# A change to a kernel

A Trainium2 kernel in raw Bass. Each change is traced through the code before it is run; then its result is given, and at the end why.

## The inputs

From the reference program:

~~~python
kernel_name = 'mk_adaln_ffn_d4_seqx_r4_2518c5'
~~~

The reference program's inputs, by name, type and shape:

~~~text
x: float32 [4, 512, 512]
fside_BxSxS_0: float32 [4, 512, 512]
cond_512: float32 [4, 128]
L0_cond_w: float32 [512]
L0_cond_u: float32 [512]
L0_ffn_w1: float32 [2048, 512]
L0_ffn_b1: float32 [2048]
L0_ffn_ln_g: float32 [2048]
L0_ffn_ln_b: float32 [2048]
L0_ffn_w2: float32 [512, 2048]
L0_ffn_b2: float32 [512]
L1_cond_w: float32 [512]
L1_cond_u: float32 [512]
L1_ffn_w_up: float32 [1024, 512]
L1_ffn_w_down: float32 [512, 1024]
L2_cond_w: float32 [512]
L2_cond_u: float32 [512]
L2_ffn_W_gate: float32 [8, 512]
L2_ffn_w_gate_proj: float32 [8, 512, 256]
L2_ffn_w_up_proj: float32 [8, 512, 256]
L2_ffn_w_down_proj: float32 [8, 256, 512]
L3_cond_w: float32 [512]
L3_cond_u: float32 [512]
L3_ffn_SU_ug: float32 [512]
L3_ffn_SU_dp: float32 [2048]
L3_ffn_Wscale_ug: float32 [4096]
L3_ffn_Wscale_dp: float32 [512]
L3_ffn_W_up: float32 [2048, 512]
L3_ffn_W_gate: float32 [2048, 512]
L3_ffn_W_down: float32 [512, 2048]
~~~

## The kernel

This version passes the check below. Parts that the changes do not touch are left out, as marked.

~~~python
from contextlib import ExitStack
import concourse.bass as bass
from concourse import mybir
F32 = mybir.dt.float32
F32R = mybir.dt.float32r
BF16 = mybir.dt.bfloat16
U32 = mybir.dt.uint32
ALU = mybir.AluOpType
ACT = mybir.ActivationFunctionType
AXIS = mybir.AxisListType
ds = bass.ds
P = 128
LAYERS = 4
BATCH, TIME, CH = 4, 512, 512
TOK = BATCH * TIME
CT = CH // P
TILES = TOK // P
TPB = TIME // P
UNITS = CT * BATCH
FF0, FF1, FF3 = 2048, 1024, 2048
# ... lines 21 to 29 left out
EXP_LN_TABLES = "natural_log_exp_and_others"
BACK = 3
class Event:
    def __init__(self, sem, step, per=1):
        self.sem, self.step, self.per, self.base = sem, step, per, 0
    def after(self, i):
        return i * (self.step // self.per) + (self.base + self.step)
def pipeline(eng, schedule, n, unroll=2, back=BACK, peel=0):
    schedule = [entry if len(entry) == 3 else entry + (1,) for entry in schedule]
    deepest = max(lag for _, lag, _ in schedule)
    back *= max(every for _, _, every in schedule)
    lead = -(-max(deepest + back, peel) // unroll) * unroll
    bodies = (n - lead) // unroll
    def step(j, base, u, peeled):
        for op, lag, every in schedule:
            if (u - lag) % every or peeled and not 0 <= j - lag < n:
                continue
            if every == 1:
                op(j - lag, (u - lag) % unroll)
            else:
                number = (u - lag) // every
                op(base(every) + number, number % (unroll // every))
    for j in range(lead):
        step(j, lambda every: 0, j, True)
    if bodies > 0:
        with eng.Fori(0, bodies) as r:
            for u in range(unroll):
                step(r * unroll + (lead + u), lambda every: r * (unroll // every) + lead // every, u, False)
    for j in range(lead + max(bodies, 0) * unroll, n + deepest):
        step(j, lambda every: 0, j, True)
class Core:
    def __init__(self, nc, ctx):
        self.nc, self.ctx, self.events, self.retired = nc, ctx, {}, []
# ... lines 63 to 74 left out
    def dma_event(self, name, tiles=1, slots=2):
        return [self.event(f"{name}{s}", 16, slots * tiles) for s in range(slots)]
    def sb(self, scope, name, shape, dtype):
        return scope.enter_context(self.nc.sbuf_tensor(name, shape, dtype))
    def pair(self, scope, name, shape, dtype):
        return [self.sb(scope, f"{name}{s}", shape, dtype) for s in range(2)]
    def banks(self, scope, name, shape, dtype=F32):
        return scope.enter_context(self.nc.psum_tensor(name, shape, dtype))
# ... lines 83 to 86 left out
def wait_dma(eng, slots, i, slot):
    if isinstance(i, int) and i < 0:
        return
    eng.wait_ge(slots[slot].sem, slots[slot].after(i - slot * slots[slot].per // len(slots)))
def up_to_last(i):
    return min(i, TILES - 1) if isinstance(i, int) else i
# ... lines 93 to 165 left out
class DownTransform:
    def __init__(self, core, scope, src, dst, h, bank, name):
        self.core, self.src, self.dst, self.h, self.bank, self.name = core, src, dst, h, bank, name
        pair = lambda n, dt: core.pair(scope, f"{name}_{n}", [P, CH], dt)
        self.a, self.hi, self.lo, self.out = pair("a", F32), pair("hi", F32R), pair("lo", F32R), pair("out", F32)
        self.loaded, self.stored = core.dma_event(f"{name}_loaded"), core.dma_event(f"{name}_stored")
        self.e = {}
    def E(self, name):
        return self.e.setdefault(name, self.core.event(f"{self.name}_{name}"))
    def on(self, eng, stage):
        return lambda i, slot: stage(eng, i, slot % 2)
# ... lines 177 to 205 left out
        advance(self.e.values(), FF3 // P)
        advance(self.loaded + self.stored, FF3 // P // 2)
class Ternary:
    def __init__(self, core, c, name, raw, parts):
        self.c, self.parts, self.raw = c, parts, raw
        self.loaded = core.dma_event(f"{name}_loaded")
        self.rounded, self.signed = core.event(f"{name}_rounded"), core.event(f"{name}_signed")
    def load(self, eng, i):
        wait(eng, self.signed, i - 2)
        done(eng.dma_start(self.raw[i % 2], self.parts[i][0]), self.loaded[i % 2])
    def round(self, eng, i):
        raw, inv = self.raw[i % 2], self.c["wscale_inv"]
        wait_dma(eng, self.loaded, i, i % 2)
        column = self.parts[i][2]
        done(eng.tensor_scalar(raw, raw, inv[:, column:column + 1], ROUND, ALU.mult, ALU.add), self.rounded)
    def sign(self, eng, i):
        wait(eng, self.rounded, i)
        done(eng.activation(self.parts[i][1], self.raw[i % 2], ACT.Sign, bias=self.c["neg_round"][:, :]),
             self.signed)
    def two_per_step(self, eng, stage):
        def op(i, slot):
            if isinstance(i, int) and 2 * i < len(self.parts):
                stage(eng, 2 * i)
# ... lines 229 to 235 stand in the diff
        self.k_in = core.dma_event(f"wkv{slots}_loaded", slots=slots)
        self.sent = core.dma_event(f"wkv{slots}_stored", slots=slots)
        self.e = {}
        buf = lambda n: [core.sb(scope, f"wkv{layer}_{n}{p}", [P, TIME], F32) for p in range(slots)]
        self.k, self.ek, self.eu, self.ekv = buf("k"), buf("ek"), buf("eu"), buf("ekv")
        self.fd, self.bd, self.fn, self.bn = buf("fd"), buf("bd"), buf("fn"), buf("bn")
    def E(self, name):
        return self.e.setdefault(name, self.core.event(f"wkv_{name}"))
    def on(self, eng, stage):
        return lambda i, slot: stage(eng, i, slot % self.slots)
    def load(self, eng, i, p):
        wait(eng, self.E("num"), i - self.slots)
        done(eng.dma_start(self.k[p][:, :], self.fside[:, ds(i * TIME, TIME)]), self.k_in[p])
    def cap(self, eng, i, p):
        wait_dma(eng, self.k_in, i, p)
        wait(eng, self.E("den"), i - self.slots)
        wait(eng, self.E("scan_d"), i - self.slots)
        wait(eng, self.E("extra_v"), i - self.slots)
        eng.tensor_scalar(self.ek[p][:, :], self.k[p][:, :], 30.0, None, ALU.min)
        done(eng.tensor_scalar(self.eu[p][:, :], self.k[p][:, :], self.u[:, ds(i, 1)], 30.0, ALU.add, ALU.min),
             self.E("capped"))
    def exps(self, eng, i, p):
        if self.gate is None:
            eng.preload_act_table_set(EXP_LN_TABLES)
        wait(eng, self.E("capped"), i)
        eng.activation(self.ek[p][:, :], self.ek[p][:, :], ACT.Exp)
        done(eng.activation(self.eu[p][:, :], self.eu[p][:, :], ACT.Exp), self.E("exps"))
    def products(self, eng, i, p):
        wait(eng, self.E("exps"), i)
        wait(eng, self.E("newton"), i - self.slots)
# ... lines 266 to 274 left out
    def scan_d(self, eng, i, p):
        wait(eng, self.E("exps"), i)
        wait(eng, self.E("ratio"), i - self.slots)
        done(self.scans(eng, i, self.ek[p], self.fd[p], self.bd[p]), self.E("scan_d"))
    def scan_n(self, eng, i, p):
        wait(eng, self.E("ekv"), i)
        wait(eng, self.E("num"), i - self.slots)
        wait_dma(eng, self.sent, i - self.slots, p)
        done(self.scans(eng, i, self.ekv[p], self.fn[p], self.bn[p]), self.E("scan_n"))
    def den(self, eng, i, p):
        fd = self.fd[p][:, :]
        wait(eng, self.E("scan_d"), i)
        done(eng.tensor_tensor(fd, fd, self.bd[p][:, :], ALU.add), self.E("both"))
        wait(eng, self.E("both"), i)
        wait(eng, self.E("extra"), i)
        done(eng.tensor_tensor(fd, fd, self.eu[p][:, :], ALU.add), self.E("den"))
        wait(eng, self.E("den"), i)
        done(eng.tensor_scalar(fd, fd, 1e-8, None, ALU.max), self.E("den_max"))
    def num(self, eng, i, p):
        fn = self.fn[p][:, :]
        wait(eng, self.E("scan_n"), i)
        done(eng.tensor_tensor(fn, fn, self.bn[p][:, :], ALU.add), self.E("both_n"))
        wait(eng, self.E("both_n"), i)
        wait(eng, self.E("extra_v"), i)
# ... lines 299 to 304 stand in the diff
        wait(eng, self.E("ln"), i)
        done(eng.activation(r0, r0, ACT.Exp, scale=-1.0), self.E("recip"))
    def divide(self, eng, i, p):
        fn, bd, r0 = self.fn[p][:, :], self.bd[p][:, :], self.ekv[p][:, :]
        wait(eng, self.E("recip"), i)
        wait(eng, self.E("both"), i)
        done(eng.tensor_tensor(bd, self.fd[p][:, :], r0, ALU.mult), self.E("residual"))
        wait(eng, self.E("residual"), i)
        done(eng.scalar_tensor_tensor(bd, bd, 2.0, r0, ALU.subtract, ALU.mult), self.E("newton"))
        wait(eng, self.E("newton"), i)
        wait(eng, self.E("num"), i)
        done(eng.scalar_tensor_tensor(fn, fn, self.neg_gain[:, ds(i, 1)], bd, ALU.mult, ALU.mult), self.E("ratio"))
    def gated(self, eng, i, p):
        fn = self.fn[p][:, :]
        wait(eng, self.E("ratio"), i)
        done(eng.tensor_tensor(fn, self.gate[:, ds(i * TIME, TIME)], fn, ALU.mult), self.E("gated"))
    def store(self, eng, i, p):
        wait(eng, self.E("ratio") if self.gate is None else self.E("gated"), i)
        done(eng.dma_start(self.out[:, ds(i * TIME, TIME)], self.fn[p][:, :]), self.sent[p])
    def stored(self, eng):
        for p in range(self.slots):
            wait_dma(eng, self.sent, UNITS - self.slots + p, p)
    def finish(self):
        advance(self.e.values(), UNITS)
        advance(self.k_in + self.sent, UNITS // self.slots)
def front(core, c, d, z_out, down_mid):
    nc = core.nc
    SLOTS = 4
    W12, WUD = FF0 // 4, FF1 // 4
# ... lines 334 to 337 left out
    with ExitStack() as s:
        gate = core.sb(s, "gate", [P, CT * TOK], F32)
        w = Wkv(core, s, c, d["fside"], z_out, 0, SLOTS, gate)
# ... lines 341 to 348 left out
        tern = Ternary(core, c, "tern1", staging,
                       [(d["w12"][:, 0, k:k + PART], c["w1t"][:, k:k + PART], 0) for k in range(0, CT * FF0, PART)])
        NP = len(tern.parts)
        block = s.enter_context(nc.Block())
        @block.sync
        def _(eng):
# ... lines 355 to 364 left out
            pipeline(eng, [(w.on(eng, w.load), 0), (load_x, 0), (dt.on(eng, dt.load), 0), (load_raw, 0),
                           (dt.on(eng, dt.store), 1), (w.on(eng, w.store), 3)], UNITS, SLOTS, SLOTS)
            for k in range(NP):
                tern.load(eng, k)
# ... lines 369 to 371 left out
        def _(eng):
# ... lines 373 to 379 left out
            pipeline(eng, [(abs_sum, 1), (dt.on(eng, dt.product), 1)], UNITS, SLOTS, SLOTS)
        @block.scalar
        def _(eng):
            def gates(i, slot):
                if isinstance(i, int) and i == 1:
                    wait(eng, x_in, 0)
                    for k in range(CT):
                        done(eng.activation(gate[:, k * TOK:(k + 1) * TOK], c["x"][:, k, :], ACT.Sigmoid), gate_done)
                    eng.preload_act_table_set(EXP_LN_TABLES)
# ... lines 389 to 392 left out
            pipeline(eng, [(absolute, 0), (w.on(eng, w.exps), 0), (dt.on(eng, dt.high), 0), (gates, 0),
                           (dt.on(eng, dt.evacuate), 1), (w.on(eng, w.recip), 1)], UNITS, SLOTS, SLOTS)
            for k in range(NP):
                tern.sign(eng, k)
        @block.gpsimd
        def _(eng):
# ... lines 399 to 401 left out
            pipeline(eng, [(gated, 3), (w.on(eng, w.products), 0), (w.on(eng, w.num), 1)], UNITS, SLOTS, SLOTS)
        @block.vector
        def _(eng):
            pipeline(eng, [(w.on(eng, w.cap), 0), (w.on(eng, w.scan_n), 1), (dt.on(eng, dt.low), 1),
                           (w.on(eng, w.scan_d), 0), (w.on(eng, w.den), 1), (w.on(eng, w.divide), 2)],
# ... lines 407 to 413 left out
            for k, total in ((0, P * CT * FF0), (2, P * CT * FF1)):
# ... lines 415 to 419 left out
            for k in range(NP):
                tern.round(eng, k)
    w.finish()
    dt.finish()
def layer0(core, c, d, z_in, w, tern):
# ... lines 425 to 428 left out
    FT = FF0 // P
    PEEL = len(tern.parts) // 2
# ... lines 431 to 433 left out
    with ExitStack() as s:
# ... lines 435 to 437 left out
        a, n, qt2 = pair("a", FF0), pair("n", FF0), pair("qt2_", FF0, BF16)
        y = pair("y", CH)
        junk = core.sb(s, "l0_junk", [P, FF0], BF16)
        ss1, m1, rr1, mr1, iv1, c1, dq1 = (col(x) for x in ("ss1", "m1", "rr1", "mr1", "iv1", "c1", "dq1"))
        mean, ss2, rstd, ss3, m3 = (col(x) for x in ("mean", "ss2", "rstd", "ss3", "m3"))
        rr3, mr3, iv3, c3, dq3 = (col(x) for x in ("rr3", "mr3", "iv3", "c3", "dq3"))
        rows = {k: core.sb(s, f"l0_row_{k}", [P, w], F32) for k, w in (("b1", FF0), ("g", FF0), ("b", FF0), ("b2", CH))}
        p_z = core.banks(s, "l0_pz", [P, CH])
        p_t = core.banks(s, "l0_pt", [P, CH])
        p_a = core.banks(s, "l0_pa", [P, FF0])
# ... lines 448 to 454 left out
        def _(eng):
            for k in rows:
                done(eng.dma_start(rows[k][:, :], d[f"l0_{k}"].to_broadcast([P, rows[k].shape[1]])), rows_in)
            def load(i, p):
                wait(eng, E("rows_of_z"), i - 2)
                done(eng.dma_start(t3(z[p][:, :]), z_in.rearrange("p (k t) -> p k t", k=CT)[:, :, ds(i * P, P)]),
                     z_loaded[p])
            pipeline(eng, [(tern.two_per_step(eng, tern.load), 0), (load, 0), (w.on(eng, w.load), 0),
                           (w.on(eng, w.store), 1)], TILES, peel=PEEL)
            w.stored(eng)
        @block.tensor
        def _(eng):
            def rows_of_z(i, p):
# ... lines 468 to 473 left out
                done(last, E("rows_of_z"))
            def cols_of_q1(i, p):
# ... lines 476 to 479 left out
                done(last, E("cols_of_q1"))
            def up(i, p):
# ... lines 482 to 485 left out
                for m in range(FF0 // 512):
                    for k in range(CT):
                        last = eng.matmul(p_a[:, m * 512:(m + 1) * 512], qt1[p][:, k * P:(k + 1) * P],
                                          w1[:, k * FF0 + m * 512:k * FF0 + (m + 1) * 512],
                                          start=(k == 0), stop=(k == CT - 1))
                done(last, E("up"))
            def cols_of_q2(i, p):
                wait(eng, E("qm2"), i)
                wait(eng, E("a"), up_to_last(i + 2))
                for k in range(FT):
                    last = eng.transpose(p_a[:, k * P:(k + 1) * P], n[p][:, k * P:(k + 1) * P], c["ident"][:, :])
                done(last, E("cols_of_q2"))
            def down(i, p):
                wait(eng, E("qt2a"), i)
                wait(eng, E("qt2b"), i)
                wait(eng, E("y"), i - 1)
                wait(eng, tern.signed, W2_PARTS - 1)
                for k in range(FT):
                    last = eng.matmul(p_y[:, :], qt2[p][:, k * P:(k + 1) * P], w2[:, k * CH:(k + 1) * CH],
                                      start=(k == 0), stop=(k == FT - 1))
                done(last, E("down"))
            def cols_of_y(i, p):
                wait(eng, E("y"), i)
                wait(eng, E("x"), i - 1)
# ... lines 510 to 516 stand in the diff
                wait(eng, E("rows_of_z"), i)
                wait(eng, E("rr1_v"), i - 2)
                wait(eng, E("ss2"), i - 1)
                done(eng.activation(junk[:, 0:CH], p_z[:, :], ACT.Square, accum_out=ss1[p][:, :]), E("ss1"))
            def q1_cols(i, p):
                wait(eng, E("cols_of_q1"), i)
                wait(eng, E("up"), i - 2)
                done(eng.activation(qt1[p][:, :], p_t[:, :], ACT.Identity, bias=c["neg_round"][:, :]), E("qt1"))
            def silu(i, p):
                wait(eng, E("a"), i)
                done(eng.activation(a[p][:, :], a[p][:, :], ACT.Silu), E("silu"))
            def gelu(i, p):
                wait(eng, E("silu"), i)
                wait(eng, E("mean"), i - 2)
                done(eng.activation(a[p][:, :], a[p][:, :], ACT.Gelu, accum_out=mean[p][:, :]), E("gelu"))
            def squares2(i, p):
                wait(eng, E("mean"), i)
                wait(eng, E("rstd_v"), i - 2)
                wait(eng, E("ss3"), i - 2)
                wait(eng, E("ss1"), i)
                done(eng.activation(junk[:, :], a[p][:, :], ACT.Square, bias=mean[p][:, :], accum_out=ss2[p][:, :]),
                     E("ss2"))
            def squares3(i, p):
                wait(eng, E("n"), i)
                wait(eng, E("rr3_v"), i - 2)
                wait(eng, E("ss1"), up_to_last(i + 2))
                wait(eng, E("ss2"), up_to_last(i + 1))
                done(eng.activation(junk[:, :], n[p][:, :], ACT.Square, accum_out=ss3[p][:, :]), E("ss3"))
            def q2_cols(i, p):
                wait(eng, E("cols_of_q2"), i)
# ... lines 547 to 554 stand in the diff
                wait(eng, E(name + "_v"), i)
                done(eng.tensor_tensor(out[p][:, :], out[p][:, :], c["minus_half"][:, :], ALU.pow), E(name))
            def rsqrt1(i, p):
                rsqrt(rr1, p, i, "rr1")
            def rsqrt2(i, p):
                rsqrt(rstd, p, i, "rstd")
            def rsqrt3(i, p):
                rsqrt(rr3, p, i, "rr3")
# ... lines 563 to 573 stand in the diff
                wait(eng, E(ready), i)
                wait(eng, E(last_use), i - 2)
                done(eng.tensor_scalar(out[p][:, :], ss[p][:, :], 1.0 / width, EPS, ALU.mult, ALU.add), E(name + "_v"))
            def scales(i, p, m, rr, mr, iv, cc, dq, wscale, tag):
                wait(eng, E("rr" + tag), i)
                wait(eng, E("m" + tag), i)
                done(eng.tensor_tensor(mr[p][:, :], m[p][:, :], rr[p][:, :], ALU.mult), E("mr" + tag))
                wait(eng, E("mr" + tag), i)
                done(eng.tensor_scalar(mr[p][:, :], mr[p][:, :], EPS, 1.0 / 127.0, ALU.max, ALU.mult), E("mc" + tag))
                wait(eng, E("mc" + tag), i)
                done(eng.reciprocal(iv[p][:, :], mr[p][:, :]), E("iv" + tag))
                wait(eng, E("dq_used" + tag), i - 2)
                done(eng.tensor_tensor(dq[p][:, :], mr[p][:, :], wscale, ALU.mult), E("dq" + tag))
                wait(eng, E("iv" + tag), i)
                done(eng.tensor_tensor(cc[p][:, :], iv[p][:, :], rr[p][:, :], ALU.mult), E("c" + tag))
            e["dq_used1"], e["dq_used3"] = E("a"), E("y")
            def max1(i, p):
                wait(eng, E("rows_of_z"), i)
                wait(eng, E("mr1"), i - 2)
                wait(eng, E("ss1"), i)
                done(eng.tensor_reduce(m1[p][:, :], p_z[:, :], AXIS.X, ALU.max, apply_absolute_value=True), E("m1"))
                mean_square(rr1, ss1, CH, i, p, "ss1", "rr1", "c1")
            def quant1(i, p):
                scales(i, p, m1, rr1, mr1, iv1, c1, dq1, c["wscales"][:, 0:1], "1")
                wait(eng, E("c1"), i)
                wait(eng, E("cols_of_q1"), i - 2)
                done(eng.tensor_scalar(qm1[p][:, :], p_z[:, :], c1[p][:, :], ROUND, ALU.mult, ALU.add), E("qm1"))
            def biased(i, p):
                wait(eng, E("up"), i)
                wait(eng, E("dq1"), i)
                wait(eng, E("t"), i - 2)
                done(eng.scalar_tensor_tensor(a[p][:, :], p_a[:, :], dq1[p][:, :], rows["b1"][:, :], ALU.mult, ALU.add),
                     E("a"))
            def negative_mean(i, p):
                wait(eng, E("gelu"), i)
                done(eng.tensor_scalar(mean[p][:, :], mean[p][:, :], -1.0 / FF0, None, ALU.mult), E("mean"))
            def deviation(i, p):
                mean_square(rstd, ss2, FF0, i, p, "ss2", "rstd", "t")
            def centred(i, p):
                wait(eng, E("rstd"), i)
                wait(eng, E("cols_of_q2"), i - 2)
                done(eng.tensor_scalar(n[p][:, :], a[p][:, :], mean[p][:, :], rstd[p][:, :], ALU.add, ALU.mult), E("t"))
            def max3(i, p):
                wait(eng, E("n"), i)
                wait(eng, E("mr3"), i - 2)
                done(eng.tensor_reduce(m3[p][:, :], n[p][:, :], AXIS.X, ALU.max, apply_absolute_value=True), E("m3"))
            def quant2(i, p):
                mean_square(rr3, ss3, FF0, i, p, "ss3", "rr3", "c3")
                scales(i, p, m3, rr3, mr3, iv3, c3, dq3, c["wscales"][:, 1:2], "3")
                wait(eng, E("c3"), i)
                wait(eng, E("ss3"), i)
                done(eng.tensor_scalar(n[p][:, :], n[p][:, :], c3[p][:, :], ROUND, ALU.mult, ALU.add), E("qm2"))
            def q2_cols(i, p):
                wait(eng, E("cols_of_q2"), i)
                wait(eng, E("down"), i - 2)
                done(eng.tensor_scalar(qt2[p][:, FF0 // 2:], p_a[:, FF0 // 2:], -ROUND, None, ALU.add), E("qt2b"))
            def y_out(i, p):
                wait(eng, E("down"), i)
                wait(eng, E("cols_of_y"), i - 2)
                done(eng.scalar_tensor_tensor(y[p][:, :], p_y[:, :], dq3[p][:, :], rows["b2"][:, :], ALU.mult, ALU.add),
                     E("y"))
            def residual(i, p):
# ... lines 636 to 645 stand in the diff
def layer1(core, c, d, ratio, w, down_mid, down_full):
    nc = core.nc
    e = {}
    def E(name):
        return e.setdefault(name, core.event(f"row_{name}"))
    OT = FF1 // P
    r_in = core.dma_event("row_ratio")
    with ExitStack() as s:
        pair = lambda n, w, dt=F32: core.pair(s, f"l1_{n}_", [P, w], dt)
        col = lambda n: core.pair(s, f"l1_{n}_", [P, 1], F32)
        rt, gate, z, zh, zl = pair("rt", CH), pair("gate", CH), pair("z", CH), pair("zh", CH, F32R), pair("zl", CH, F32R)
        qm1, qt1 = pair("qm1_", CH), pair("qt1_", CH, BF16)
        relu, h, hh, hl = pair("relu", FF1), pair("h", FF1), pair("hh", FF1, F32R), pair("hl", FF1, F32R)
        qm2, qt2, y = pair("qm2_", FF1), pair("qt2_", FF1, BF16), pair("y", CH)
        m1, iv1, c1, dq1, ds1 = (col(x) for x in ("m1", "iv1", "c1", "dq1", "ds1"))
        m2, iv2, c2, dq2 = (col(x) for x in ("m2", "iv2", "c2", "dq2"))
        p_z = core.banks(s, "l1_pz", [P, CH])
        p_t = core.banks(s, "l1_pt", [P, CH])
        p_u = core.banks(s, "l1_pu", [P, FF1])
        p_g = core.banks(s, "l1_pg", [P, FF1])
        p_y = core.banks(s, "l1_py", [P, CH])
        p_x = p_t
        p_h = core.banks(s, "l1_ph", [P, CH])
# ... lines 669 to 681 left out
        def _(eng):
# ... lines 683 to 687 left out
            pipeline(eng, [(load, 0), (w.on(eng, w.load), 0), (dt.on(eng, dt.load), 0), (dt.on(eng, dt.store), 1),
                           (w.on(eng, w.store), 1)], TILES)
# ... lines 690 to 692 left out
        def _(eng):
            def hadamard_z(i, p):
# ... lines 695 to 703 left out
                done(last, E("rows_of_z"))
            def cols_of_q1(i, p):
# ... lines 706 to 710 left out
                done(last, E("cols_of_q1"))
            def up(i, p):
# ... lines 713 to 719 left out
                done(last, E("up"))
# ... lines 721 to 731 left out
            def cols_of_q2(i, p):
# ... lines 733 to 736 left out
                done(last, E("cols_of_q2"))
            def down(i, p):
# ... lines 739 to 743 left out
                done(last, E("down"))
            def cols_of_y(i, p):
# ... lines 746 to 750 left out
                done(last, E("cols_of_y"))
            pipeline(eng, [(down, 3), (hadamard_z, 0), (cols_of_q2, 2), (cols_of_q1, 0),
                           (up, 0), (cols_of_y, 3), (dt.on(eng, dt.product), 0), (hadamard_h, 1)], TILES)
        @block.scalar
        def _(eng):
            def split_z(i, p):
                wait(eng, E("z"), i)
                wait(eng, E("rows_of_z"), i - 2)
                wait(eng, E("zl"), i - 2)
                done(eng.activation(zh[p][:, :], z[p][:, :], ACT.Copy), E("zh"))
            def round1(i, p):
                wait(eng, E("c1"), i)
                wait(eng, E("cols_of_q1"), i - 2)
                done(eng.activation(qm1[p][:, :], p_z[:, :], ACT.Identity, bias=c["pos_round"][:, :],
                                    scale=c1[p][:, :]), E("qm1"))
            def q1_cols(i, p):
                wait(eng, E("cols_of_q1"), i)
                wait(eng, E("up"), i - 2)
                done(eng.activation(qt1[p][:, :], p_t[:, :], ACT.Identity, bias=c["neg_round"][:, :]), E("qt1"))
            def relu_h(i, p):
                wait(eng, E("up"), i)
# ... lines 772 to 777 left out
            def round2(i, p):
                wait(eng, E("c2"), i)
                wait(eng, E("cols_of_q2"), i - 2)
                done(eng.activation(qm2[p][:, :], p_g[:, :], ACT.Identity, bias=c["pos_round"][:, :],
                                    scale=c2[p][:, :]), E("qm2"))
            def y_out(i, p):
                wait(eng, E("down"), i)
                wait(eng, E("cols_of_y"), i - 2)
                done(eng.activation(y[p][:, :], p_y[:, :], ACT.Identity, scale=dq2[p][:, :]), E("y"))
            def gate_row(i, p):
                wait(eng, E("x_copy"), i)
                done(eng.activation(gate[p][:, :], gate[p][:, :], ACT.Sigmoid), E("gate"))
            pipeline(eng, [(gate_row, 0), (split_z, 0), (dt.on(eng, dt.high), 0), (dt.on(eng, dt.evacuate), 1), (w.on(eng, w.exps), 0), (round2, 2), (round1, 0), (y_out, 3),
                           (q1_cols, 0), (w.on(eng, w.recip), 1), (relu_h, 0)], TILES)
        @block.gpsimd
        def _(eng):
            def gated(i, p):
                wait_dma(eng, r_in, i, p)
                wait(eng, E("zl"), i - 2)
                wait(eng, E("gate"), i)
                done(eng.tensor_tensor(z[p][:, :], gate[p][:, :], rt[p][:, :], ALU.mult), E("z"))
# ... lines 799 to 802 left out
            pipeline(eng, [(gated, 0), (w.on(eng, w.products), 0), (w.on(eng, w.num), 0), (square, 0)], TILES)
        @block.vector
        def _(eng):
# ... lines 806 to 817 left out
            def x_copy(i, p):
                wait(eng, E("z"), i - 2)
                done(eng.tensor_copy(t3(gate[p][:, :]), x_tile(i)), E("x_copy"))
            def low_z(i, p):
                wait(eng, E("zh"), i)
                wait(eng, E("rows_of_z"), i - 2)
                done(eng.tensor_tensor(zl[p][:, :], z[p][:, :], zh[p][:, :].bitcast(F32), ALU.subtract), E("zl"))
            def quant1(i, p):
                wait(eng, E("rows_of_z"), i)
# ... lines 827 to 838 left out
            def quant2(i, p):
# ... lines 840 to 844 left out
            def q2_cols(i, p):
                wait(eng, E("cols_of_q2"), i)
                wait(eng, E("down"), i - 2)
                done(eng.tensor_scalar(qt2[p][:, :], p_u[:, :], -ROUND, None, ALU.add), E("qt2"))
            def residual(i, p):
                wait(eng, E("cols_of_y"), i)
# ... lines 851 to 854 left out
            pipeline(eng, [(x_copy, 0), (w.on(eng, w.cap), 0), (low_h, 1), (residual, 4), (low_z, 0), (dt.on(eng, dt.low), 0), (quant2, 2),
                           (quant1, 0), (w.on(eng, w.scan_d), 0), (q2_cols, 2), (w.on(eng, w.scan_n), 0),
                           (w.on(eng, w.den), 0), (w.on(eng, w.divide), 1)], TILES)
    advance(e.values(), TILES)
    advance(r_in, TILES // 2)
# ... lines 860 to 862 left out
class Chain:
    def __init__(self, core, name, length):
        self.event, self.length, self.n = core.event(name), length, 0
# ... lines 866 to 870 left out
class LayerInput:
    def __init__(self, core, scope, c, d, layer, ratio, weights_t, banks):
        self.core, self.c, self.d, self.layer, self.ratio, self.weights_t = core, c, d, layer, ratio, weights_t
        self.zhi = core.sb(scope, f"zhi{layer}", [P, CT, TOK], F32R)
        self.zlo = core.sb(scope, f"zlo{layer}", [P, CT, TOK], F32R)
        self.g = core.pair(scope, f"in{layer}_g", [P, TIME], F32)
        self.banks = banks
        self.ratio_in = [core.event(f"in_ratio{b}", 16) for b in range(BATCH)]
        self.const_in = core.event(f"in{layer}_constants", 16)
        self.e = {}
        if layer == 2:
            self.wg = core.sb(scope, "rt_wg", [P, CT, EXPERTS], F32)
            self.wgh = core.sb(scope, "rt_wgh", [P, CT, EXPERTS], F32R)
            self.wgl = core.sb(scope, "rt_wgl", [P, CT, EXPERTS], F32R)
            self.index = core.sb(scope, "rt_index", [P, EXPERTS], F32)
            self.logit_t = core.sb(scope, "rt_logit_t", [EXPERTS, TIME], F32)
            self.weight_t = core.sb(scope, "rt_weight_t", [EXPERTS, TIME], F32)
            small = lambda n, w, dt=F32: core.sb(scope, f"rt_{n}", [P, TPB, w], dt)
            self.top, self.top_i, self.top_f, self.score = (small("top", 8), small("top_i", 8, U32),
                                                            small("top_f", 8), small("score", 8))
            self.first, self.second, self.pair2 = small("first", 8), small("second", 8), small("pair2", 2)
            self.mx, self.total, self.inv, self.sum2, self.inv2 = (small(n, 1) for n in
                                                                   ("mx", "total", "inv", "sum2", "inv2"))
            self.chain = Chain(core, "rt_chain", 20)
            self.sent = core.event("rt_weights_sent", 16)
        else:
            self.H = core.sb(scope, "in3_H", [P, 1, CT, CT, P], F32R)
            self.H_built, self.H_last = core.event("hadamard_built"), 6
            self.su = core.sb(scope, "in3_su", [P, CT], F32)
    def E(self, name):
        return self.e.setdefault(name, self.core.event(f"in{self.layer}_{name}"))
    def on(self, eng, stage):
        return lambda i, slot: stage(eng, i) if isinstance(i, int) and i < BATCH else None
# ... lines 904 to 918 left out
    def gate_and_round(self, eng, i):
        def gate(n):
            wait(eng, self.E("z_low"), n - 2)
            done(eng.activation(self.g[n % 2][:, :], self.x(n // CT)[:, n % CT, :], ACT.Sigmoid), self.E("gate"))
        if i == 0:
            gate(0)
        for n in range(i * CT, (i + 1) * CT):
            if n + 1 < BATCH * CT:
                gate(n + 1)
# ... lines 928 to 990 left out
    def z(self, eng, i):
        wait(eng, self.ratio_in[i], 0)
        for n in range(i * CT, (i + 1) * CT):
            k, g = n % CT, self.g[n % 2][:, :]
            ratio, low, x = self.high(i)[:, k, :].bitcast(F32), self.low(i)[:, k, :], self.x(i)[:, k, :]
            wait(eng, self.E("gate"), n)
# ... lines 997 to 1050 left out
def gated_ffn(core, c, d, layer, ratio, weights_t):
# ... lines 1052 to 1054 left out
        return e.setdefault(name, core.event(f"ffn_{name}", step, per))
    N, U = NCHUNK * BATCH, 2 * BATCH
    w_in, w2_in = E("weights_loaded", 16, BATCH), core.dma_event("ffn_down_loaded", BATCH)
    row_in = core.dma_event("ffn_row_loaded")
    consts = core.event("ffn_constants", 16)
    w_hi, w_lo = E("weights_hi", BATCH, BATCH), E("weights_lo", BATCH, BATCH)
    with ExitStack() as s:
        raw = core.sb(s, f"ffn{layer}_raw", [P, WCOLS], F32)
        wh = core.pair(s, f"ffn{layer}_wh", [P, WCOLS], F32R)
        wl = core.pair(s, f"ffn{layer}_wl", [P, WCOLS], F32R)
        hf = core.pair(s, f"ffn{layer}_h", [P, TIME], F32)
        hh = [core.pair(s, f"ffn{layer}_hh{t}_", [P, TIME], F32R) for t in range(HT)]
        hl = [core.pair(s, f"ffn{layer}_hl{t}_", [P, TIME], F32R) for t in range(HT)]
        if layer == 2:
            rows = core.pair(s, "ffn2_rows", [P, TIME], F32)
        else:
            ws = core.sb(s, "ffn3_ws", [P, 2, NCHUNK, HT], F32)
            su = core.sb(s, "ffn3_su", [P, NCHUNK, HT], F32)
            gate_s = core.sb(s, "ffn3_gate_scale", [P, NCHUNK, BATCH], F32)
            up_s = core.sb(s, "ffn3_up_scale", [P, NCHUNK, BATCH], F32)
            gate_c = core.pair(s, "ffn3_gate_chunk", [P, HT], F32)
            out_s = core.sb(s, "ffn3_out_scale", [P, CT], F32)
        p_g = [core.banks(s, f"ffn{layer}_pg{t}", [P, TIME]) for t in range(HT)]
# ... lines 1078 to 1084 stand in the diff
            return parts[slot // BATCH][:, at:at + P]
        @block.sync
        def _(eng):
            inp.loads(eng)
            if layer == 3:
                done(eng.dma_start(ws[:, :, :, :].rearrange("p a b t -> p (a b t)"), d["wscale_ug"]), consts)
                done(eng.dma_start(su[:, :, :].rearrange("p b t -> p (b t)"), d["su_dp"]), consts)
                done(eng.dma_start(out_s[:, :], d["wscale_dp"]), consts)
            def load_row(i, slot):
                if isinstance(i, int) and i < BATCH:
                    wait(eng, inp.sent, i)
                wait(eng, E("h1"), i - 2)
                done(eng.dma_start(rows[slot % 2][:, :], weights_t[ds(i, 1), :].to_broadcast([P, TIME])),
                     row_in[slot % 2])
            def load(i, slot):
                if slot % BATCH:
                    return
                wait(eng, w_hi, i - BATCH)
                wait(eng, w_lo, i - BATCH)
                if layer == 2:
                    done(eng.dma_start(raw[:, :], d["moe"][ds(i * (P // BATCH), P), :]), w_in)
                else:
                    done(eng.dma_start(raw[:, 0:2 * GU], d["gated"][ds(i * (P // BATCH), P), :]), w_in)
# ... lines 1108 to 1114 left out
            pipeline(eng, [(load, 0)] + extra, N, U)
# ... lines 1116 to 1118 left out
        def _(eng):
            def high(i, slot):
# ... lines 1121 to 1125 left out
                wait(eng, E("down"), i - U + BATCH - 1)
                done(eng.activation(wh[slot // BATCH][:, :], raw[:, :], ACT.Copy), w_hi)
            def silu(i, slot):
                for t in range(HT):
                    wait(eng, E(f"gate{t}"), i)
# ... lines 1131 to 1137 left out
                    done(eng.activation(hf[t][:, :], p_g[t][:, :], ACT.Silu, scale=scale), E(f"silu{t}"))
                for t in range(HT):
                    wait(eng, E(f"h{t}"), i)
                    wait(eng, E("down"), i - 2)
                    wait(eng, E(f"hl{t}"), i - 2)
                    done(eng.activation(hh[t][slot % 2][:, :], hf[t][:, :], ACT.Copy), E(f"hh{t}"))
            if w:
                pipeline(eng, [(inp.on(eng, inp.gate_and_round), 1), (high, 1),
                               (inp.on(eng, inp.logits_out), 2), (inp.on(eng, inp.exp), 2),
                               (silu, BATCH), (inp.on(eng, inp.weights_out), 2),
                               (w.on(eng, w.exps), 2, 2), (w.on(eng, w.recip), 3, 2)], N, U)
            else:
                pipeline(eng, [(inp.on(eng, inp.gate_and_round), 1), (high, 1),
                               (inp.on(eng, inp.round_transformed), 2), (silu, BATCH)], N, U)
        @block.gpsimd
        def _(eng):
# ... lines 1154 to 1164 left out
            if w:
                pipeline(eng, [(low, 1), (w.on(eng, w.products), 2, 2), (low_h, BATCH), (w.on(eng, w.num), 3, 2)], N, U)
            else:
                pipeline(eng, [(low, 1), (low_h, BATCH)], N, U)
        @block.tensor
        def _(eng):
            def gate_up(i, slot):
# ... lines 1172 to 1175 left out
                for t in range(HT):
                    for which, ps, free, ev in (("gate", p_g[t], f"silu{t}", f"gate{t}"), ("up", p_u[t], f"h{t}", f"up{t}")):
# ... lines 1178 to 1185 left out
            def down(i, slot):
# ... lines 1187 to 1191 left out
                for o in range(CT):
                    n = 0
                    for k in range(HT):
                        for w, h in ((wh, hh), (wh, hl), (wl, hh)):
                            last = eng.matmul(p_o[:, o, :], chunk_w(w, slot, "down", k, o), h[k][slot % 2][:, :],
                                              start=(n == 0), stop=(n == 3 * HT - 1))
                            n += 1
                done(last, E("down"))
            pipeline(eng, [(inp.on(eng, inp.logits if layer == 2 else inp.fwht), 2), (gate_up, BATCH)]
                     + ([(inp.on(eng, inp.cols), 2)] if layer == 2 else []) + [(down, BATCH + 1)], N, U)
        @block.vector
        def _(eng):
# ... lines 1204 to 1212 left out
            def hidden(i, slot):
# ... lines 1214 to 1220 left out
                for t in range(HT):
                    wait(eng, E(f"up{t}"), i)
                    wait(eng, E(f"silu{t}"), i)
# ... lines 1224 to 1234 left out
            def add(i, slot):
                tb = slot % BATCH
                x = c["x"][:, :, tb * TIME:(tb + 1) * TIME]
                wait(eng, E("down"), i)
# ... lines 1239 to 1246 left out
            if w:
                pipeline(eng, [(inp.on(eng, inp.z), 1), (inp.on(eng, inp.route), 2), (hidden, BATCH), (add, BATCH + 1),
                               (w.on(eng, w.cap), 2, 2), (w.on(eng, w.scan_d), 2, 2), (w.on(eng, w.scan_n), 3, 2),
                               (w.on(eng, w.den), 3, 2), (w.on(eng, w.divide), 3, 2)], N, U)
            else:
                pipeline(eng, [(inp.on(eng, inp.z), 1), (inp.on(eng, inp.low_transformed), 2), (hidden, BATCH),
# ... lines 1253 to 1262 left out
def build(nc, d, out):
    ctx = ExitStack()
    with ctx:
        core = Core(nc, ctx)
        ratio = nc.dram_tensor("ratio", [P, LAYERS * CT * TOK], F32).ap()
        down_mid, down_full = (nc.dram_tensor(n, [FF3, CH], F32).ap() for n in ("down3_mid", "down3_full"))
        weights_t = nc.dram_tensor("router_weights", [EXPERTS * BATCH, TIME], F32).ap()
        d = dict(d, down3=down_full)
        sb = lambda n, shape, dt=F32: core.sb(ctx, n, shape, dt)
        c = {
            "ident": sb("ident", [P, P]), "ones": sb("ones", [P, P]),
            "neg_round": sb("neg_round", [P, 1]), "pos_round": sb("pos_round", [P, 1]),
            "minus_half": sb("minus_half", [P, 1]),
            "u16": sb("u16", [P, LAYERS * CT]), "u64": sb("u64", [P, LAYERS * CT, BATCH]),
            "decay": sb("decay", [P, LAYERS * CT, BATCH]), "neg_gain": sb("neg_gain", [P, LAYERS * CT, BATCH]),
            "wscales": sb("wscales", [P, 4]), "wscale_inv": sb("wscale_inv", [P, 4]),
            "H128": sb("H128", [P, P], F32R),
            "x": sb("x", [P, CT, TOK]),
        }
        for n in ("u64", "decay", "neg_gain"):
            c[n + "f"] = c[n][:, :, :].rearrange("p a b -> p (a b)")
        def of_layer(layer):
            return ratio[:, layer * CT * TOK:(layer + 1) * CT * TOK]
        setup_tables(core, c, d)
        ternary = ExitStack()
        c["wut"] = core.sb(ternary, "wut", [P, CT * FF1], BF16)
        c["wdt"] = core.sb(ternary, "wdt", [P, CT * FF1], BF16)
        with ExitStack() as s:
            c["w1t"] = core.sb(s, "w1t", [P, CT * FF0], BF16)
            c["w2t"] = core.sb(s, "w2t", [P, CT * FF0], BF16)
            front(core, c, d, of_layer(0), down_mid)
            PART = 1024
# ... lines 1295 to 1301 stand in the diff
        for prefix in ("row_", "down_", "wkv2_", "wkv4_"):
            core.retire(prefix)
        c["ratio3"] = of_layer(3)
        for layer in (2, 3):
            gated_ffn(core, c, d, layer, of_layer(layer), weights_t)
        with nc.Block() as block:
            @block.sync
            def _(eng):
                sent = core.event("out_sent", 16)
                done(eng.dma_start(out, c["x"][:, :, :].rearrange("p k t -> p (k t)")), sent)
                wait(eng, sent, 0)
def kernel(**inputs):
    import numpy as np
    import concourse.bacc as bacc
    from concourse.bass_utils import run_bass_kernel_spmd
    I = {k: np.asarray(v) for k, v in inputs.items()}
    def on_partitions(a):
        return np.ascontiguousarray(a.reshape(a.shape[0] // P, P, -1).transpose(1, 0, 2).reshape(P, -1))
    def column(a):
        return np.ascontiguousarray(a.reshape(-1, P).T)
    def chunked(gate, up):
        parts = [w.reshape(NCHUNK, CT, P, CHUNK).transpose(0, 2, 1, 3).reshape(NCHUNK * P, GU) for w in (gate, up)]
        return parts
# ... lines 1325 to 1332 left out
    arrays = {
        "x": on_partitions(I["x"].reshape(TOK, CH).T),
        "fside": on_partitions(I["fside_BxSxS_0"].reshape(TOK, CH).T),
# ... lines 1336 to 1362 left out
~~~

## The check

Each version is built for the chip and then run in the instruction-level simulator with its race detector on. The run must end, and the outputs must be finite and agree with the reference within bounds. A version can fail by a data race, a semaphore race, a deadlock, NaN or inf, wrong values, a read of memory that it has not written, or a refusal by the build. The simulator fills memory that was never written with NaN and refuses most reads of bytes that still belong to an earlier tile. The race detector takes semaphore waits and drains, with what follows from them, as order. Queue order serves between TensorE's matmuls and transposes, except in the row-tile case below; on another engine it does not order a compute instruction's write after an earlier compute instruction's read, whatever the distance. It also counts as data races, when nothing orders them, two engines on one PSUM bank and 32-partition quadrant, reads included; two matmuls from different row tiles of one tiling mode into one bank and quadrant; and two Pool instructions in which different Q7 cores both read or both write the same 16 partitions, the cores being counted from each operand's start partition. A wait on an engine's compute instruction covers its earlier compute instructions. Most reads of SBUF or PSUM bytes last written under another tensor's name are refused, padding included.

## Change 1, to the kernel above

~~~diff
--- before.py
+++ after.py
@@ -229,7 +229,8 @@
                 stage(eng, 2 * i + 1)
         return op
 class Wkv:
-    def __init__(self, core, scope, c, fside, out, layer, slots, gate=None):
+    def __init__(self, core, scope, c, fside, out, layer, slots, gate=None, recip_apart=False):
+        self.recip_apart = recip_apart
         self.core, self.fside, self.out, self.slots, self.gate = core, fside, out, slots, gate
         of_layer = lambda t: t[:, layer * UNITS:(layer + 1) * UNITS]
         self.u, self.decay, self.neg_gain = of_layer(c["u64f"]), of_layer(c["decayf"]), of_layer(c["neg_gainf"])
@@ -299,6 +300,8 @@
         done(eng.tensor_tensor(fn, fn, self.k[p][:, :], ALU.add), self.E("num"))
     def recip(self, eng, i, p):
         r0 = self.ekv[p][:, :]
+        if self.recip_apart:
+            eng.preload_act_table_set(EXP_LN_TABLES)
         wait(eng, self.E("den_max"), i)
         wait(eng, self.E("scan_n"), i)
         done(eng.activation(r0, self.fd[p][:, :], ACT.Ln), self.E("ln"))
@@ -510,7 +513,7 @@
                 for k in range(CT):
                     last = eng.transpose(p_x[:, k * P:(k + 1) * P], y[p][:, k * P:(k + 1) * P], c["ident"][:, :])
                 done(last, E("cols_of_y"))
-            pipeline(eng, [(rows_of_z, 0), (down, 3), (cols_of_q1, 0), (up, 0), (cols_of_y, 3), (cols_of_q2, 2)], TILES)
+            pipeline(eng, [(rows_of_z, 0), (cols_of_q1, 0), (up, 0), (down, 3), (cols_of_q2, 2), (cols_of_y, 3)], TILES)
         @block.scalar
         def _(eng):
             def squares1(i, p):
@@ -547,8 +550,8 @@
                 wait(eng, E("down"), i - 2)
                 done(eng.activation(qt2[p][:, 0:FF0 // 2], p_a[:, 0:FF0 // 2], ACT.Identity,
                                     bias=c["neg_round"][:, :]), E("qt2a"))
-            pipeline(eng, [(tern.two_per_step(eng, tern.sign), 0), (squares1, 0), (w.on(eng, w.exps), 0), (squares3, 2), (q1_cols, 0),
-                           (w.on(eng, w.recip), 1), (silu, 0), (gelu, 0), (squares2, 0), (q2_cols, 2)], TILES, peel=PEEL)
+            pipeline(eng, [(tern.two_per_step(eng, tern.sign), 0), (squares1, 0), (squares3, 2), (q2_cols, 3), (q1_cols, 0),
+                           (w.on(eng, w.exps), 0), (silu, 0), (gelu, 0), (squares2, 0), (w.on(eng, w.recip), 0)], TILES, peel=PEEL)
         @block.gpsimd
         def _(eng):
             def rsqrt(out, p, i, name):
@@ -563,11 +566,12 @@
             def gain(i, p):
                 wait(eng, E("t"), i)
                 done(eng.tensor_tensor(n[p][:, :], n[p][:, :], rows["g"][:, :], ALU.mult), E("gain"))
+            def shift(i, p):
                 wait(eng, E("gain"), i)
                 done(eng.tensor_tensor(n[p][:, :], n[p][:, :], rows["b"][:, :], ALU.add), E("n"))
             wait(eng, rows_in, 3)
-            pipeline(eng, [(rsqrt2, 1), (rsqrt1, 0), (gain, 1), (w.on(eng, w.products), 0), (rsqrt3, 2),
-                           (w.on(eng, w.num), 0)], TILES)
+            pipeline(eng, [(rsqrt1, 0), (gain, 1), (rsqrt3, 2), (w.on(eng, w.products), 0), (shift, 1),
+                           (w.on(eng, w.num), 0), (rsqrt2, 0)], TILES)
         @block.vector
         def _(eng):
             def mean_square(out, ss, width, i, p, ready, name, last_use):
@@ -636,10 +640,11 @@
                 wait(eng, E("cols_of_y"), i)
                 done(eng.tensor_tensor(x_tile(i), x_tile(i), t3(p_x[:, :]), ALU.add), E("x"))
             wait(eng, rows_in, 3)
-            pipeline(eng, [(tern.two_per_step(eng, tern.round), 0), (w.on(eng, w.cap), 0), (max1, 0), (centred, 1), (w.on(eng, w.scan_d), 0), (quant1, 0),
-                           (max3, 2), (y_out, 3), (w.on(eng, w.den), 1), (biased, 0), (residual, 3),
-                           (w.on(eng, w.divide), 1), (quant2, 2), (w.on(eng, w.scan_n), 0), (negative_mean, 0),
-                           (q2_cols, 2), (deviation, 0)], TILES, peel=PEEL)
+            pipeline(eng, [(tern.two_per_step(eng, tern.round), 0), (centred, 1), (max1, 0), (quant1, 0),
+                           (w.on(eng, w.cap), 0), (max3, 2), (w.on(eng, w.divide), 1), (biased, 0),
+                           (w.on(eng, w.scan_d), 0), (w.on(eng, w.scan_n), 0), (quant2, 2), (w.on(eng, w.den), 0),
+                           (y_out, 3), (negative_mean, 0), (q2_cols, 2), (residual, 3), (deviation, 0)],
+                     TILES, peel=PEEL)
     advance(e.values(), TILES)
     advance(z_loaded, TILES // 2)
     w.finish()
@@ -1078,7 +1083,7 @@
         p_u = [core.banks(s, f"ffn{layer}_pu{t}", [P, TIME]) for t in range(HT)]
         p_o = core.banks(s, f"ffn{layer}_po", [P, CT, TIME])
         inp = LayerInput(core, s, c, d, layer, ratio, weights_t, p_o)
-        w = Wkv(core, s, c, d["fside"], c["ratio3"], 3, 1) if layer == 2 else None
+        w = Wkv(core, s, c, d["fside"], c["ratio3"], 3, 1, recip_apart=True) if layer == 2 else None
         block = s.enter_context(nc.Block())
         def chunk_w(parts, slot, which, k, o):
             at = {"gate": k * CHUNK, "up": GU + k * CHUNK, "down": 2 * GU + k * CH}[which] + o * P
@@ -1295,7 +1300,7 @@
             parts = [(d["w12"][:, 1, k:k + PART], c["w2t"][:, k:k + PART], 1) for k in range(0, CT * FF0, PART)]
             for j, name in enumerate(("wut", "wdt")):
                 parts += [(d["wud"][:, j, k:k + PART], c[name][:, k:k + PART], 2 + j) for k in range(0, CT * FF1, PART)]
-            layer0(core, c, d, of_layer(0), Wkv(core, s, c, d["fside"], of_layer(1), 1, 2),
+            layer0(core, c, d, of_layer(0), Wkv(core, s, c, d["fside"], of_layer(1), 1, 2, recip_apart=True),
                    Ternary(core, c, "tern2", [t[:, :] for t in core.pair(s, "tern2_raw", [P, PART], F32)], parts))
         with ternary, ExitStack() as s:
             layer1(core, c, d, of_layer(1), Wkv(core, s, c, d["fside"], of_layer(2), 2, 2), down_mid, down_full)
~~~

### Trace

1. The hunks, in order.
   - `Wkv.__init__` gains `recip_apart`.
   - `recip` preloads `EXP_LN_TABLES` when that flag is set. No buffer is touched.
   - layer0 TensorE: `up` and `cols_of_q1` move ahead of `down`, and `cols_of_q2` moves ahead of `cols_of_y`. Touches p_t, p_a, p_y, p_x.
   - layer0 ScalarE: `q2_cols` goes from lag 2 to 3, `recip` from lag 1 to 0, and the order changes. Touches junk, qt2, p_a, ekv.
   - layer0 Pool: `gain` splits into `gain` and `shift`, `rsqrt2` goes from lag 1 to 0, and `rsqrt3` moves ahead of `products`. Touches n, rr3, rstd, ek, ekv.
   - layer0 VectorE: full reorder. `scan_d` and `scan_n` now stand before `quant2`, and `den` goes to lag 0.
   - `gated_ffn` and `build` pass `recip_apart=True`.

2. Constructor and preload. `self.recip_apart` is set before any use. The default False keeps front and layer1 as they were. The preload is the same call that `exps` makes. It loads the set holding exp and ln, which `recip` uses for Ln and then Exp, so the functions match the set.

3. TensorE and p_a. Does `cols_of_q2(j-2)` overwrite p_a while tile j-3 is still being read? In step j, `down(j-3)` is issued first, and it waits `E("qt2a"), i` and `E("qt2b"), i` for tile j-3. Both readers are therefore finished. At the tail, step 16 runs `down(13)` before `cols_of_q2(14)`, which is the same protection.

4. `up(j)` now precedes `down(j-3)`, so `down`'s waits no longer shield it from the reads of p_a for tile j-3. The waits at the head of `up` (lines 482 to 485) are left out. Whether they name qt2a and qt2b at i-3 cannot be read, so nothing is concluded here.

5. ScalarE `q2_cols(j-3)` in step j needs `cols_of_q2(j-3)`, issued by TensorE in step j-1. `squares3(j-2)` ahead of it needs `E("n")` of j-2 (Pool `shift`, step j-1), ss1 of j and ss2 of j-1. `squares1(j)` is just ahead on the same queue, and `squares2(j-1)` is in the previous step. No cycle in those.

6. Pool `gain`/`shift`. `shift(i)` keeps `wait(eng, E("gain"), i)` before its in-place add, so the read-after-write on n stays guarded. Between them stand `rsqrt3` and `products`, which touch other buffers. `gain(j-1)` needs `E("t")` of j-1, from `centred(j-1)` early in VectorE step j. That one needs rstd of j-1, from Pool `rsqrt2(j-1)` at the end of step j-1, which needs `deviation(j-1)`, the last entry of VectorE step j-1. This chain moves forward.

7. Pool `rsqrt3(j-2)` before `products(j)`. `rsqrt` waits `E(name + "_v")`, here rr3_v at i = j-2. Who increments it? `mean_square(rr3, ss3, FF0, i, p, "ss3", "rr3", "c3")`, whose `done(..., E(name + "_v"))` is called only inside `quant2`. `max3` is a plain reduce and does not call it. So Pool in step j stands at `rsqrt3(j-2)` until VectorE has reached `quant2(j-2)`.

8. What does VectorE pass before `quant2(j-2)` in step j? The new list has `(biased, 0), (w.on(eng, w.scan_d), 0), (w.on(eng, w.scan_n), 0), (quant2, 2)`. `scan_n(j)` begins with `wait(eng, E("ekv"), i)` at i = j. The ekv increment lies in left-out lines. Could another stage than `products` make it? The bodies of `load`, `cap`, `exps`, `scan_d`, `den`, `num`, `recip`, `divide` and `store` show only other events. `products` is the only remaining scheduled stage that writes ekv, and its tail is in the left-out stretch. `products` runs on Pool.

9. Run by hand, TILES = 16.
   - Pool has no peel: deepest 2 plus back 3 gives 5, rounded to lead = 6, so steps 0 to 5 are unrolled. VectorE has peel 8 (16 parts // 2), so step 2 is unrolled there too.
   - Steps 0 and 1: `rsqrt3(-2)`, `rsqrt3(-1)`, `quant2(-2)` and `quant2(-1)` are skipped by `not 0 <= j - lag < n`. Pool reaches `products(0)` and `products(1)`, and ekv comes to 2.
   - Step 2, Pool: `rsqrt1(2)`, `gain(1)`, then `rsqrt3(0)` waits for rr3_v >= 1. It is 0, since `quant2(0)` has not run. `products(2)` is behind it.
   - Step 2, VectorE: `centred(1)`, `max1(2)`, `quant1(2)`, `cap(2)`, `max3(0)`, `divide(1)`, `biased(2)`, `scan_d(2)`, then `scan_n(2)` waits for ekv >= 3. It is 2. `quant2(0)` is behind it.

10. Can either queue go past its wait? The Trainium skill's PSUM page states that the ScalarE, VectorE and GpSimdE queues are strict FIFO, and each engine's program issues its waits in order. So `quant2(0)` cannot pass `scan_n(2)`, nor can `products(2)` pass `rsqrt3(0)`. The two wait on each other for ever.

11. Was this cycle open before? Pool had `products` (lag 0) ahead of `rsqrt3` (lag 2), and VectorE had `quant2` ahead of `scan_n`. Neither half of the cycle existed there. The change reverses both.

12. Does anything stop sooner? Steps 0 and 1 of the Wkv chain: `den(0)` on VectorE needs scan_d and extra of tile 0. `recip(0)`, last in ScalarE's step, needs den_max and scan_n, both issued in VectorE step 0. `negative_mean(0)` needs `gelu(0)`, which is ahead of `recip(0)`. `divide(0)` in step 1 needs recip of 0. All of these move forward. Front runs its own unchanged schedules before layer0.

13. Weighing. The cycle scan_n(2) -> products(2) -> rsqrt3(0) -> quant2(0) -> scan_n(2) holds under every timing and is met at the third tile of layer0. The possible p_a race of step 4 rests on unseen lines and would concern `up(3)` at the earliest, one step after the stall. The forecast is that the kernel stops in layer0, with VectorE waiting on ekv and Pool on rr3_v.

Verdict before the run: it deadlocks (chance of passing: 3 in 100).

### Result

The version deadlocked.

~~~text
DeadlockException: Deadlock detected!
simulate(): machine quiescent with 6 timeline(s) still parked — deadlock:
  Core 0: DVE waits for PL, PL waits for DVE.
  The program has branches, so an instruction said to be still to come may never run.
  Core 0: DVE is stuck at I-2967 (EventSemaphore, just before kernel.py:274): wkv_ekv (Sem141) is 18 and must be >= 19. PL I-2656 (TensorTensor, kernel.py:267) would add 1, but comes 2 instructions after I-2653, where PL is stuck; 23 more instructions would add to it.
  Core 0: PL is stuck at I-2653 (TensorTensor, kernel.py:559): row_rr3_v (Sem188) is 0 and must be >= 1. DVE I-2971 (TensorScalarPtr, kernel.py:580) would add 1, but comes 3 instructions after I-2967, where DVE is stuck; 9 more instructions would add to it.
  Core 0: ACT is stuck at I-2294 (EventSemaphore, just before kernel.py:540): row_mean (Sem183) is 2 and must be >= 3. DVE I-2993 (TensorScalarPtr, kernel.py:613) would add 1, but comes 16 instructions after I-2967, where DVE is stuck; 7 more instructions would add to it.
  Core 0: SP is stuck at I-1473 (DMACopy, kernel.py:326): wkv_ratio (Sem145) is 18 and must be >= 19. DVE I-3042 (TensorScalarPtr, kernel.py:319) would add 1, but comes 45 instructions after I-2967, where DVE is stuck; 29 more instructions would add to it.
  Core 0: PE is stuck at I-1671 (EventSemaphore, just before kernel.py:499): row_qm2 (Sem174) is 0 and must be >= 1. ACT I-4963 (Activation, kernel.py:786) would add 1, but comes 244 instructions after I-2294, where ACT is stuck; 17 more instructions would add to it.
~~~

## Trying a fix

Steps 7 to 9 found it: DVE at `scan_n(2)` has wkv_ekv 18 (front's 16 plus 2) of 19, PL at `rsqrt3(0)` has row_rr3_v 0 of 1. Breaking either reversal suffices; moving `scan_n` behind `quant2` keeps the new Pool order.

~~~diff
--- before.py
+++ after.py
@@ -643,5 +643,5 @@
             pipeline(eng, [(tern.two_per_step(eng, tern.round), 0), (centred, 1), (max1, 0), (quant1, 0),
                            (w.on(eng, w.cap), 0), (max3, 2), (w.on(eng, w.divide), 1), (biased, 0),
-                           (w.on(eng, w.scan_d), 0), (w.on(eng, w.scan_n), 0), (quant2, 2), (w.on(eng, w.den), 0),
+                           (w.on(eng, w.scan_d), 0), (quant2, 2), (w.on(eng, w.scan_n), 0), (w.on(eng, w.den), 0),
                            (y_out, 3), (negative_mean, 0), (q2_cols, 2), (residual, 3), (deviation, 0)],
                      TILES, peel=PEEL)
~~~

VectorE now reaches `quant2(j-2)` without needing `products(j)`, so rr3_v arrives, Pool passes `rsqrt3(j-2)`, and ekv follows for `scan_n(j)`. `den`, `num` and `recip` still find `scan_n` in the same step, and no buffer gains a new user. The remaining risk is p_a: `up(j)` now precedes `down(j-3)`, and its own waits are left out. They likely name both readers, so a pass is favoured. Chance of passing: 77 in 100.

The patched version passed the check.

The run confirms that the stall is gone and that no race shows; it does not prove each hunk alone, and the patched version was not run on a chip. The patch cures the fault. It gives up one swap of the change: `scan_n(j)` again stands behind the waits in `quant2(j-2)`. Putting `products` ahead of `rsqrt3` on Pool is another place, untested. What the forecast says of `up`'s left-out waits was a guess.

## Why change 1 failed

The deciding rule is that an in-order queue cannot reach an increment that stands behind its own unmet wait. It comes from the code's wait order and the Trainium skill's PSUM page, which calls the VectorE and GpSimdE queues strict FIFO. Before the change, `products` stood ahead of `rsqrt3` and `quant2` ahead of `scan_n`, so neither wait stood before the other's producer. The ACT, SP and PE stalls follow from VectorE's. A chip would hang too; not run there.

The trace in hindsight. Steps 7 to 10 decided it and hold. The counts in step 9, ekv at 2 with 3 needed, are relative to the base of 16 that `front` leaves, and match the printed 18 and 19.

Step 8 rested on left-out lines for the ekv increment; the message settles it by naming a Pool instruction that would add to it. Step 4 left open whether `up` is ordered after the reads of p_a. The stall hid this, but the patched version keeps the same TensorE order and shows no race in the check.

To carry over. When stages are reordered on one engine or several, list for each wait the stage that increments it, helper calls inside stages included, and run the steps from the first in which the stages concerned are all active (here step 2, for lags 0 and 2) to the first in which none of their waits is skipped for a negative index, to see whether the waits, and the increments that stand behind them, close a cycle, on one engine or over several.
